# A change to a kernel

A Trainium2 kernel in raw Bass. Each change is traced through the code before it is run; then its result is given, and at the end why.

## The inputs

From the reference program:

~~~python
kernel_name = 'mk_vit_tower_d1_tok_img256_r4_30f2f9'
~~~

The reference program's inputs, by name, type and shape:

~~~text
x: float32 [4, 64, 64, 64]
L0_tok_qkv_w: float32 [192, 64]
L0_tok_qkv_b: float32 [192]
L0_tok_proj_w: float32 [64, 64]
L0_tok_proj_b: float32 [64]
L0_attn_W_dbc: float32 [64, 48]
L0_attn_W_dt: float32 [16, 64]
L0_attn_b_dt: float32 [64]
L0_attn_A_log: float32 [64, 16]
L0_attn_D: float32 [64]
L0_ffn_router_w: float32 [32, 64]
L0_ffn_router_b: float32 [32]
L0_ffn_W1: float32 [32, 64, 16]
L0_ffn_b1: float32 [32, 16]
L0_ffn_W2: float32 [32, 16, 64]
L0_ffn_b2: float32 [32, 64]
~~~

## The kernel

This version passes the check below. Parts that the changes do not touch are left out, as marked.

~~~python
from contextlib import ExitStack
import concourse.bass as bass
from concourse import mybir
F32 = mybir.dt.float32
I32 = mybir.dt.int32
BF16 = mybir.dt.bfloat16
ALU = mybir.AluOpType
ACT = mybir.ActivationFunctionType
AX = mybir.AxisListType
P = 128
C = 64
NH, HD = 8, 8
# ... lines 13 to 16 left out
SLOTS = BATCH * L // P
QUADS = SLOTS // 4
# ... lines 19 to 22 left out
NE, HID = 32, 16
BIG = 1e30
SCALE = float(HD) ** -0.5
LN_EPS = 1e-5
SCAN_EPS = 1e-12
TAIL = 64
BLK = 504
# ... lines 30 to 32 left out
K_IDENT = 0
# ... lines 34 to 44 left out
def vit_layer(nc, x, qkv_w, qkv_b, proj_w, proj_b, w_dbc, w_dt, b_dt, a_log, d_skip,
              router_w, router_b, w1, b1, w2, b2, consts, out):
    ctx = ExitStack()
    with ctx:
        def sb(name, shape, dt=F32):
            return ctx.enter_context(nc.sbuf_tensor(name, shape, dt))
        def sem(name):
            return ctx.enter_context(nc.semaphore(name))
        psum = ctx.enter_context(nc.psum_tensor("psum", [P, 8, 512], F32))
        banks = [psum[:, i, :] for i in range(8)]
        kc = sb("kc", [P, K_END])
        h_all = sb("h_all", [P, SLOTS, C])
# ... lines 57 to 67 left out
        ident = kc[:, K_IDENT:K_IDENT + P]
# ... lines 69 to 73 left out
        with ExitStack() as st1:
# ... lines 75 to 101 left out
            x_turned, x_even, x_odd = sem("x_turned"), sem("x_even"), sem("x_odd")
# ... lines 103 to 106 left out
            def copy_x(eng, op, n, *kind):
                rho, j, c4 = n // 8, n // 2 % 4, n % 2
                eng.wait_ge(x_turned, n + 1)
# ... lines 110 to 125 left out
            with nc.Block() as block:
# ... lines 127 to 140 left out
                def _(act):
# ... lines 142 to 148 left out
                    for n in range(0, 16, 2):
                        copy_x(act, act.activation, n, ACT.Copy).then_inc(x_even, 1)
# ... lines 151 to 158 left out
                def _(pool):
# ... lines 160 to 168 left out
                    for qk in range(2):
                        for eta in range(2):
# ... lines 171 to 177 left out
                            pool.tensor_tensor(dst[0], part(w_qkv_t), trig(K_COSR), ALU.mult).then_inc(rot_made, 1)
                            pool.tensor_tensor(dst[1], part(w_swap), trig(K_SINR), ALU.mult).then_inc(rot_made, 1)
# ... lines 180 to 190 left out
                def _(pe):
# ... lines 192 to 197 left out
                    pe.matmul(banks[3][:, 0:2], kc[0:C, K_PERM:K_PERM + P], b_raw[0:C, :], start=True, stop=True,
                              skip_group_check=True).then_inc(wt_done, 1)
                    pe.matmul(banks[1][:, 0:2], kc[C:P, K_PERM:K_PERM + P], b_raw[C:P, :], start=True, stop=True,
                              skip_group_check=True).then_inc(wt_done, 1)
                    pe.wait_ge(prep, 3)
                    for n in range(16):
# ... lines 204 to 210 left out
                        t.then_inc(x_turned, 1)
# ... lines 212 to 214 left out
                    pe.matmul(banks[3][:, 0:C], spread[:, :], w_ext[:, :], start=True, stop=True,
                              skip_group_check=True).then_inc(w_out_done, 1)
                    for half in range(2):
                        if half == 1:
                            pe.wait_ge(scan_in, 16 * 9)
                            pe.transpose(banks[0][0:RANK, 0:P], wd[:, 0:RANK], ident).then_inc(wdt_turned, 1)
# ... lines 221 to 238 left out
                def _(dve):
# ... lines 240 to 257 left out
                    for qk in range(2):
                        dve.tensor_scalar(rb_t[:, :], kc[:, K_COSC:K_COSC + 8], bqk[:, qk:qk + 1],
                                          SCALE if qk == 0 else 1.0, ALU.mult, ALU.mult).then_inc(prep, 1)
                        dve.tensor_scalar(rbias[:, qk, :], kc[:, K_SINC:K_SINC + 8], bqk_swap[:, qk:qk + 1],
                                          SCALE if qk == 0 else 1.0, ALU.mult, ALU.mult).then_inc(prep, 1)
                        done += 2
                        dve.wait_ge(prep, done)
                        dve.tensor_tensor(rbias[:, qk, :], rbias[:, qk, :], rb_t[:, :], ALU.add).then_inc(prep, 1)
# ... lines 266 to 268 left out
                    for n in range(1, 16, 2):
                        copy_x(dve, dve.tensor_copy, n).then_inc(x_odd, 1)
                        if n == 1:
                            dve.wait_ge(row_in, 32)
                            dve.tensor_copy(spread[0:C, 0:72].rearrange("p (n m) -> p n m", n=NH)[:, :, 0:HD],
                                            ident[0:C, 0:C].rearrange("p (n m) -> p n m", n=NH)).then_inc(spread_set, 1)
                            dve.tensor_copy(spread[0:C, HD:HD + 1], bv_col[:, :]).then_inc(spread_set, 1)
                            dve.tensor_copy(spread[C:C + 1, HD:HD + 1], ident[C:C + 1, C:C + 1]).then_inc(spread_set, 1)
# ... lines 277 to 279 left out
                    dve.tensor_reduce(nmean[:, :], w_out[:, 0:C], AX.X, ALU.add, negate=True).then_inc(mean_done, 1)
                    dve.wait_ge(mean_done, 2)
                    dve.scalar_tensor_tensor(w_out[:, C:P], nmean[:, :].broadcast_to([P, C]), 1.0 / C, w_out[:, 0:C],
                                             ALU.mult, ALU.add).then_inc(mean_done, 1)
                    for m in range(32):
                        dst, psum_in, bias, scale = copy_qk(dve, m, 1 - m % 2)
                        dve.tensor_scalar(dst, psum_in, scale, bias, ALU.mult, ALU.add).then_inc(qk_dve, 1)
# ... lines 287 to 295 left out
                    dve.tensor_scalar(a_neg[:, :], a_neg[:, :], -1.0, None, ALU.mult).then_inc(a_done, 1)
# ... lines 297 to 302 left out
def attention(nc, t):
    kc, h_all, xT, qkT, u_all, banks, psum = (t[n] for n in ("kc", "h_all", "xT", "qkT", "u_all", "banks", "psum"))
    w_v, w_out = t["w_v"], t["w_out"]
    ident = kc[:, K_IDENT:K_IDENT + P]
    with ExitStack() as ctx:
        def sb(name, shape, dt=F32):
            return ctx.enter_context(nc.sbuf_tensor(name, shape, dt))
# ... lines 310 to 321 left out
        o_t = sb("o_t", [72, 4 * P])
        xc = sb("xc", [P, 2, 4, C])
        sq = sb("sq", [P, 4, C])
        ssum = sb("ssum", [P, 4])
        var = sb("var", [P, 4])
        mhalf = sb("mhalf", [P, 4])
        rstd = sb("rstd", [P, 4])
        xh = sb("xh", [P, 4, C])
# ... lines 330 to 335 left out
        inv_done, o_done, proj_done = sem("inv_done"), sem("o_done"), sem("proj_done")
        o_turned, o_copied = sem("o_turned"), sem("o_copied")
        h_done, xc_done = sem("h_done"), sem("xc_done")
        sq_done, ssum_done, var_done = sem("sq_done"), sem("ssum_done"), sem("var_done")
        rstd_done, xh_done = sem("rstd_done"), sem("xh_done")
# ... lines 341 to 345 left out
        def live(i, lag):
            return 0 <= i - lag < QUADS
        def first(i, lag=0):
            return i - lag <= 0
        with nc.Block() as block:
            @block.sync
            def _(sp):
                def fetch(i, par):
# ... lines 354 to 356 left out
                    for eta in range(2):
                        for g in range(4):
                            a, b = 64 * eta + 16 * g, 32 * g + 16 * eta
                            sp.dma_start(raw[b:b + 16, par, :, :, :].rearrange("p q s k -> p q (s k)"),
                                         qkT[a:a + 16, :, bass.ds(i * 256, 256)]).then_inc(qk_staged[par], 16)
# ... lines 362 to 375 left out
            def _(pool):
# ... lines 377 to 389 left out
                def body(i, par):
                    if live(i, 3):
                        pool.wait_ge(var_done, i - 2)
                        pool.tensor_tensor(rstd[:, :], var[:, :], mhalf[:, :], ALU.pow).then_inc(rstd_done, 1)
# ... lines 394 to 396 left out
                        pool.tensor_tensor(xh[:, :, :], xc[:, 1 - par, :, :],
                                           rstd[:, :].unsqueeze(2).broadcast_to([P, 4, C]), ALU.mult
                                           ).then_inc(xh_done, 1)
                    if live(i, 2):
                        pool.wait_ge(xc_done, i - 1)
                        if not first(i, 2):
                            pool.wait_ge(ssum_done, i - 2)
                        pool.tensor_tensor(sq[:, :, :], xc[:, par, :, :], xc[:, par, :, :], ALU.mult
                                           ).then_inc(sq_done, 1)
# ... lines 406 to 409 left out
            def _(pe):
# ... lines 411 to 435 left out
                def products(i, par, f):
                    pe.wait_ge(prob_t_done, i * 4 + (2 * f + 2))
                    if f == 0:
                        pe.wait_ge(v_copied, i * 2 + 2)
                        if not first(i):
                            pe.wait_ge(o_done, i)
# ... lines 442 to 452 left out
                def turn_o(i):
                    pe.wait_ge(o_done, i + 1)
                    if not first(i):
                        pe.wait_ge(h_done, i)
# ... lines 457 to 460 left out
                    m.then_inc(o_turned, 1)
                def turn_u(i, now):
                    pe.wait_ge(xh_done, i + 1)
                    pe.wait_ge(o_done, min(now, QUADS))
# ... lines 465 to 479 left out
                def project(i):
                    pe.wait_ge(o_copied, i + 1)
# ... lines 482 to 505 left out
            def _(act):
# ... lines 507 to 509 left out
                def copy_t(i, f):
                    for half in range(2):
# ... lines 512 to 514 left out
                        act.activation(prob_t[:, f, 4 * half:4 * half + 4, :].rearrange("p j q -> p (j q)"),
                                       banks[4 + half][:, :], ACT.Copy).then_inc(prob_t_done, 1)
# ... lines 517 to 525 left out
                def copy_o(i):
                    act.wait_ge(o_turned, i + 1)
                    if not first(i):
                        act.wait_ge(proj_done, i)
                    act.activation(o_t[:, :], banks[7][0:72, :], ACT.Copy).then_inc(o_copied, 1)
                projected = banks[7].rearrange("p (s o d) -> p s o d", s=4, o=2)
                act.wait_ge(ones_set, 2)
                def body(i, par):
                    if live(i, 4):
# ... lines 535 to 537 left out
                        act.activation(raster(u_all, at), banks[6][:, 0:256].rearrange(
                            "p (k r x) -> p k r x", k=2, r=8), ACT.Copy).then_inc(u_copied, 1)
# ... lines 540 to 548 left out
                    if live(i, 1):
                        act.wait_ge(proj_done, i)
                        if not first(i, 2):
                            act.wait_ge(xh_done, i - 2)
                        act.activation(xc[:, 1 - par, :, :], projected[:, :, 1, :], ACT.Copy).then_inc(xc_done, 1)
                        act.activation(h_all[:, bass.ds(i * 4 - 4, 4), :], projected[:, :, 0, :], ACT.Copy
                                       ).then_inc(h_done, 1)
                steps(act, body)
            @block.vector
            def _(dve):
# ... lines 559 to 563 left out
                def lower(i, f):
                    sc = psum[:, 0:4, f * 256:f * 256 + 256].rearrange("p g (h k) -> p g h k", k=WIN)
                    dve.wait_ge(scores_done, i * 4 + 4)
                    dve.tensor_reduce(top[:, f, :].rearrange("p (g h) -> p g h", g=4), sc, AX.X, ALU.max).then_inc(top_done, 1)
# ... lines 568 to 573 left out
                def normalise(i):
# ... lines 575 to 578 left out
                    if not first(i):
                        dve.wait_ge(o_turned, i)
                    dve.tensor_tensor(o_st[:, :, :], pv, inv[:, :].unsqueeze(2).broadcast_to([P, 32, 9]), ALU.mult
                                      ).then_inc(o_done, 1)
                def body(i, par):
# ... lines 584 to 588 left out
                    if live(i, 2):
                        dve.wait_ge(sq_done, i - 1)
                        dve.tensor_reduce(ssum[:, :], sq[:, :, :], AX.X, ALU.add).then_inc(ssum_done, 1)
                        dve.wait_ge(ssum_done, i - 1)
                        dve.tensor_scalar(var[:, :], ssum[:, :], 1.0 / C, LN_EPS, ALU.mult, ALU.add
                                          ).then_inc(var_done, 1)
                steps(dve, body)
def raster(arr, at):
    a = arr[:, bass.ds(at, 7 * SIDE + 32)]
    return bass.AP(tensor=a.tensor, offset=a.offset, ap=[list(a.ap[0]), [16, 2], [SIDE, 8], [1, 16]],
                   dep_tracking_offset=a.dep_tracking_offset)
def scan_and_experts(nc, t, moe, out):
    with ExitStack() as ctx:
        def sb(name, shape, dt=F32):
            return ctx.enter_context(nc.sbuf_tensor(name, shape, dt))
        t["w1x"] = sb("w1x", [P, NE, HID])
        t["w2x"] = sb("w2x", [P, 4, C])
        t["b1c"] = sb("b1c", [P, 4])
# ... lines 607 to 610 left out
        t["rb_row"] = sb("rb_row", [P, NE])
# ... lines 612 to 614 left out
def selective_scan(nc, ctx, t, moe):
    router_w, router_b, w1, b1, w2, b2 = moe
    w1x, w2x, b1c, b2p, b2r, rwx, rb_row, rw = (
        t[n] for n in ("w1x", "w2x", "b1c", "b2p", "b2r", "rwx", "rb_row", "rw"))
    kc, psum, u, y, du, later, w_delta, wd, b_col, d_col, a_neg = (
        t[n] for n in ("kc", "psum", "u", "y", "du", "later", "w_delta", "wd", "b_col", "d_col", "a_neg"))
    ident = kc[:, K_IDENT:K_IDENT + P]
    def sb(name, shape, dt=F32):
        return ctx.enter_context(nc.sbuf_tensor(name, shape, dt))
    def sem(name):
        return ctx.enter_context(nc.semaphore(name))
    STEP = 1024
# ... lines 627 to 637 left out
    RING = 3
# ... lines 639 to 689 left out
    def rest(eng, mine, some, start, full, near, none=lambda states: None):
        with eng.If(some > 0):
            with eng.Fori(SLOW, NS) as n:
                start(n)
                is_far = eng.value_load(alive_n[0:1, bass.ds(n, 1)], min_val=0, max_val=P)
                is_near = eng.value_load(alive_n[0:1, bass.ds(n + NS, 1)], min_val=0, max_val=P)
# ... lines 696 to 706 left out
    with nc.Block() as block:
        @block.sync
        def _(sp):
# ... lines 710 to 712 left out
            for g in range(4):
                sp.dma_start(b1c[:, g:g + 1], b1[8 * g:8 * g + 8, :].rearrange("e (h o) -> (e h) o", o=1)
# ... lines 715 to 722 left out
        def _(pe):
# ... lines 724 to 740 left out
            pe.transpose(psum[:, 7, 0:NE], rw[:, :, :], kc[0:NE, 0:NE]).then_inc(rw_turned, 1)
# ... lines 742 to 770 left out
            def accumulate():
                pe.wait_ge(tail_prod, 4)
                for n in range(NS):
                    m = pe.matmul(psum[:, 7, 0:P], ident, tail_a[:, n * P:n * P + P], start=(n == 0), stop=(n == NS - 1))
# ... lines 775 to 805 left out
        def _(act):
# ... lines 807 to 870 left out
            def skipped(k):
                act.activation(block_of(y, k), block_of(u, k), ACT.Copy, scale=d_col[:, 0:1]).then_inc(y_set, 1)
# ... lines 873 to 903 left out
        def _(pool):
            pool.memset(later[:, L - 1:L], 0.0).then_inc(last_set, 1)
            pool.memset(later[:, 2 * L - 1:2 * L], 0.0).then_inc(last_set, 1)
            pool.tensor_tensor(wide[:, 0:NS], u_tail.unsqueeze(1).broadcast_to([P, NS, 2, TAIL]),
                               wd[:, RANK:RANK + NS].unsqueeze(2).unsqueeze(3).broadcast_to([P, NS, 2, TAIL]),
                               ALU.mult).then_inc(wide_b, 1)
# ... lines 910 to 924 left out
            def tail_argument(m):
# ... lines 926 to 928 left out
                pool.tensor_tensor(tail_a[:, m * 1024:m * 1024 + 1024].rearrange("p (n a t) -> p n a t", a=2, t=TAIL),
                                   a_neg[:, m * 8:m * 8 + 8].unsqueeze(2).unsqueeze(3).broadcast_to(wide_t),
                                   later_tail.unsqueeze(1).broadcast_to(wide_t), ALU.mult).then_inc(tail_arg, 1)
            def times_u(k):
                pool.wait_ge(suffix_done, k + 1)
                pool.tensor_tensor(du[:, part(k)], du[:, part(k)], u[:, part(k)], ALU.mult).then_inc(du_pool, 1)
            def tail_times(j):
                pool.wait_ge(tail_ln, j // 2 + 1)
                pool.wait_ge(du_pool, 2)
                pool.tensor_tensor(tail_a[:, piece(j)].rearrange("p (n a t) -> p n a t", a=2, t=TAIL),
                                   tail_a[:, piece(j)].rearrange("p (n a t) -> p n a t", a=2, t=TAIL),
                                   du_tail.unsqueeze(1).broadcast_to([P, 4, 2, TAIL]), ALU.mult).then_inc(tail_du, 1)
# ... lines 941 to 962 left out
            def duc(q, blk, r):
                pool.wait_ge(lnc_done, q + 1)
                pool.wait_ge(du_pool, CH)
                pool.tensor_tensor(cums[r], cums[r], block_of(du, blk), ALU.mult).then_inc(duc_done, 1)
            def add(q, blk):
# ... lines 968 to 971 left out
                pool.tensor_tensor(block_of(y, blk), block_of(y, blk), ratio, ALU.add).then_inc(y_added, 1)
            def tail_product(j):
                pool.wait_ge(tail_sum, j + 1)
                pool.wait_ge(tail_gain, j + 1)
                pool.tensor_tensor(tail_a[:, piece(j)], tail_a[:, piece(j)], tail_b[:, piece(j)], ALU.mult
# ... lines 977 to 979 left out
            with pool.If(alive_of[0][0] > 0):
                duc(0, 0, 0)
                for k in range(BLOCKS - 1):
                    duc(k + 1, k + 1, (k + 1) % RING)
                    add(k, k)
# ... lines 985 to 994 left out
            def kept_back():
                with pool.If(alive_of[0][1] > 0):
                    add(BLOCKS - 1, BLOCKS - 1)
            with pool.If(alive_of[1][0] > 0):
                duc(BLOCKS, 0, BLOCKS % RING)
                kept_back()
                for k in range(BLOCKS - 1):
                    duc(BLOCKS + k + 1, k + 1, (BLOCKS + k + 1) % RING)
                    add(BLOCKS + k, k)
                add(2 * BLOCKS - 1, BLOCKS - 1)
            with pool.Else():
                with pool.If(alive_of[1][1] > 0):
                    duc(BLOCKS, BLOCKS - 1, BLOCKS % RING)
                    kept_back()
                    add(BLOCKS, BLOCKS - 1)
# ... lines 1010 to 1014 left out
            def start(n):
# ... lines 1016 to 1018 left out
                pool.tensor_copy(a_n[:, :], a_neg[:, bass.ds(n, 1)]).then_inc(rep_staged, 1)
                pool.wait_ge(rep_staged, n * 5 + 1)
                for w, at in ((w_b[0], RANK), (w_c[0], RANK + NS)):
                    for b in range(2):
                        q = slice(64 * b, 64 * b + 64)
                        pool.tensor_copy(w[q, q], wd[q, bass.ds(n + at, 1)].to_broadcast([64, 64])
                                         ).then_inc(rep_staged, 1)
                pool.wait_ge(rep_staged, n * 5 + 5)
            def full(n):
                for k in range(BLOCKS):
                    duc(n * BLOCKS + k, k, k % RING)
                    add(n * BLOCKS + k, k)
            def near(n):
                duc(n * BLOCKS + (BLOCKS - 1), BLOCKS - 1, (BLOCKS - 1) % RING)
                add(n * BLOCKS + (BLOCKS - 1), BLOCKS - 1)
# ... lines 1034 to 1036 left out
        def _(dve):
            dve.memset(knee[:, :], KNEE).then_inc(knee_set, 1)
            dve.memset(rwx[:, :, :], 0.0).then_inc(rwx_zeroed, 1)
            dve.tensor_scalar(knee_b[:, :], b_col[:, :], -1.0, KNEE, ALU.mult, ALU.add).then_inc(knee_set, 1)
# ... lines 1041 to 1044 left out
            dve.tensor_tensor(wide[:, NS:2 * NS], u_tail.unsqueeze(1).broadcast_to([P, NS, 2, TAIL]),
                              wd[:, RANK + NS:RANK + 2 * NS].unsqueeze(2).unsqueeze(3).broadcast_to([P, NS, 2, TAIL]),
                              ALU.mult).then_inc(wide_c, 1)
            dve.wait_ge(unit_set, 1)
            def delta(k):
                dve.wait_ge(ln_done, k + 1)
                b = Z_BANK[k % 3]
                dve.scalar_tensor_tensor(du[:, part(k)], psum[:, b:b + 2, :].rearrange("p b n -> p (b n)"), b_col[:, 0:1],
                                         tmp(k), ALU.add, ALU.max).then_inc(delta_done, 1)
            def suffix(k):
# ... lines 1055 to 1058 left out
                first = 0.0
                if k >= 2:
                    dve.wait_ge(suffix_done, k - 1)
                    first = later[:, chunk(k) + STEP - 1:chunk(k) + STEP]
                dve.tensor_tensor_scan(backwards(later, at - 1, n), unit.to_broadcast([P, n]), backwards(du, at, n),
                                       first, ALU.mult, ALU.add).then_inc(suffix_done, 1)
            def tail_times_b(j):
                dve.wait_ge(tail_bc, j + 1)
                dve.wait_ge(tail_du, j + 1)
                dve.tensor_tensor(tail_a[:, piece(j)], tail_a[:, piece(j)], psum[:, WIDE_BANK[j], :], ALU.mult
                                  ).then_inc(tail_term, 1)
            def tail_run(j):
                dve.wait_ge(tail_term, j + 1)
                for at in (j * PIECE, j * PIECE + 2 * P):
                    m = dve.tensor_tensor_scan(tail_a[:, at:at + 2 * P], segments, tail_a[:, at:at + 2 * P], 0.0,
                                               ALU.mult, ALU.add)
                m.then_inc(tail_sum, 1)
            def tail_times_c(j):
                dve.wait_ge(tail_bc, j + 5)
                dve.wait_ge(tail_rec, 1)
                dve.tensor_tensor(tail_b[:, piece(j)], tail_b[:, piece(j)], psum[:, WIDE_BANK[j + 4], :], ALU.mult
                                  ).then_inc(tail_gain, 1)
            dve.tensor_scalar(carried, u_tail, d_col[:, 0:1], None, ALU.mult).then_inc(tail_y, 1)
# ... lines 1082 to 1091 left out
            dve.tensor_tensor(decay, a_neg[:, :].unsqueeze(1).broadcast_to([P, 2, NS]),
                              low.unsqueeze(2).broadcast_to([P, 2, NS]), ALU.mult).then_inc(rmin_done, 1)
# ... lines 1094 to 1100 left out
            for b in range(2):
                q = slice(64 * b, 64 * b + 64)
                dve.tensor_copy(rwx[q, b, :], psum[q, 7, 0:NE]).then_inc(rw_read, 1)
# ... lines 1104 to 1107 left out
            dve.tensor_reduce(alive_n[:, 2 * NS:2 * NS + 1], psum[0:1, 7, NS + SLOW:2 * NS], AX.X, ALU.max
# ... lines 1109 to 1127 left out
            def body(q, r, fresh):
# ... lines 1129 to 1131 left out
                dve.tensor_tensor(a, a, psum[:, 0:2, 0:BLK], ALU.mult).then_inc(term_done, 1)
                dve.wait_ge(term_done, q + 1)
                for half in range(HALVES):
                    first = 0.0 if fresh else cums[(r - 1) % RING][:, half, BLK - 1:BLK]
                    m = dve.tensor_tensor_scan(a[:, half, :], unit.to_broadcast([P, BLK]), a[:, half, :],
                                               first, ALU.mult, ALU.add)
# ... lines 1138 to 1142 left out
                dve.tensor_tensor(ratio, a, psum[:, 5:7, 0:BLK], ALU.mult).then_inc(ratio_done, 1)
                dve.wait_ge(ratio_done, q + 1)
                dve.wait_ge(c_done, q + 1)
                dve.tensor_tensor(ratio, ratio, psum[:, 2:4, 0:BLK], ALU.mult).then_inc(out_done, 1)
# ... lines 1147 to 1150 left out
            def carry(n, r):
                dve.wait_ge(tail_y, n * 2 + 1)
                for half in range(HALVES):
                    g = tail_b[:, n * P + half * TAIL:n * P + half * TAIL + TAIL] if isinstance(n, int) else (
                        tail_b[:, bass.ds(n * P + half * TAIL, TAIL)])
                    dve.scalar_tensor_tensor(carried[:, half, :], g, cums[r][:, half, BLK - 1:BLK], carried[:, half, :],
                                             ALU.mult, ALU.add).then_inc(tail_y, 1)
# ... lines 1158 to 1194 left out
            dve.wait_ge(y_tail_set, 1)
            dve.tensor_tensor(y_tail, y_tail, psum[:, 7, 0:P].rearrange("p (a t) -> p a t", a=2), ALU.add
                              ).then_inc(y_tail_set, 1)
def backwards(arr, at, n):
    ap = arr[:, at + n - 1:at + n]
    return bass.AP(tensor=ap.tensor, offset=ap.offset, ap=[list(ap.ap[0]), [-1, n]])
def store_quad(eng, out, src, i, done):
    at = i // 2 * 512 + i % 2 * 32 + i // 16 * L
    flat = out.rearrange("b t d -> (b t) d")
    for k in range(2):
        for b2 in range(2):
            a = flat[bass.ds(at + (k * 16 + b2 * L), 1), :]
            dst = bass.AP(tensor=a.tensor, offset=a.offset, ap=[[SIDE * C, 8], [C, 16], [1, C]],
                          dep_tracking_offset=a.dep_tracking_offset)
            eng.dma_start(dst, src[:, 2 * k + b2, :]).then_inc(done, 16)
def experts(nc, ctx, t, out):
    kc, psum, y, h_all, w1x, w2x, b1c, b2p, rwx, rb_row = (
        t[n] for n in ("kc", "psum", "y", "h_all", "w1x", "w2x", "b1c", "b2p", "rwx", "rb_row"))
    ident = kc[:, K_IDENT:K_IDENT + P]
    def sb(name, shape, dt=F32):
        return ctx.enter_context(nc.sbuf_tensor(name, shape, dt))
    def sem(name):
        return ctx.enter_context(nc.semaphore(name))
    off = sb("off", [P, NE, HID], BF16)
    ident_b = sb("ident_b", [P, P], BF16)
    y_st = sb("y_st", [P, 2, P])
    h_seen = sb("h_seen", [P, 1])
    nsum = sb("m_nsum", [P, 4])
    xc = sb("m_xc", [P, 4, C])
    sq = sb("m_sq", [P, 4, C])
    ssum = sb("m_ssum", [P, 4])
    var = sb("m_var", [P, 4])
# ... lines 1227 to 1233 stand in the diff
    best_rank = sb("best_rank", [P, 4])
    mark = sb("mark", [P, 4, 3, NE], BF16)
    mark_t = sb("mark_t", [96, 2, 2 * P], BF16)
    hid = sb("hid", [P, 4, 4 * P])
    o_t = sb("m_o_t", [P, 2, P])
    out_st = sb("out_st", [P, 4, C])
    power_set, masks_set = sem("m_power_set"), sem("masks_set")
    y_staged, y_turned, h_done = sem("y_staged"), sem("y_turned"), sem("m_h_done")
    nsum_done, xc_done, sq_done, ssum_done = sem("m_nsum_done"), sem("m_xc_done"), sem("m_sq_done"), sem("m_ssum_done")
    var_done, rstd_done, xh_done = sem("m_var_done"), sem("m_rstd_done"), sem("m_xh_done")
    x_turned, x_copied, logits_done, lg_done = sem("m_x_turned"), sem("m_x_copied"), sem("logits_done"), sem("lg_done")
    best_done, eq_done, rank_done, chosen = sem("best_done"), sem("eq_done"), sem("rank_done"), sem("chosen")
    mark_turned, mark_copied = sem("mark_turned"), sem("mark_copied")
    x_half = sem("x_half")
    hid_done, relu_act, relu_dve = sem("hid_done"), sem("relu_act"), sem("relu_dve")
    o_done, o_copied, o_turned = sem("m_o_done"), sem("m_o_copied"), sem("m_o_turned")
# ... lines 1250 to 1256 stand in the diff
            body(i)
    def live(i, lag):
        return not isinstance(i, int) or 0 <= i - lag < QUADS
    def first(i, lag=0):
        return isinstance(i, int) and i - lag <= 0
    with nc.Block() as block:
        @block.sync
        def _(sp):
            with sp.Fori(0, QUADS) as i:
                sp.wait_ge(out_made, i + 1)
                store_quad(sp, out, out_st[:, :, :], i, stored)
            sp.wait_ge(stored, QUADS * 64)
        @block.gpsimd
        def _(pool):
            pool.memset(mhalf[:, :], -0.5).then_inc(power_set, 1)
            pool.tensor_copy(ident_b[:, :], ident).then_inc(masks_set, 1)
            pool.tensor_scalar(off[:, :, :], kc[:, K_EYE:K_EYE + NE].unsqueeze(2).to_broadcast([P, NE, HID]),
                               1.0, BIG, ALU.subtract, ALU.mult).then_inc(masks_set, 1)
            pool.wait_ge(power_set, 1)
            def body(i):
                if not live(i, 0):
                    return
                pool.wait_ge(xc_done, i + 1)
                pool.tensor_tensor(sq[:, :, :], xc[:, :, :], xc[:, :, :], ALU.mult).then_inc(sq_done, 1)
                pool.wait_ge(var_done, i + 1)
                pool.tensor_tensor(rstd[:, :], var[:, :], mhalf[:, :], ALU.pow).then_inc(rstd_done, 1)
                pool.wait_ge(rstd_done, i + 1)
                if not first(i):
                    pool.wait_ge(x_turned, i)
                pool.tensor_tensor(xh[:, :, :], xc[:, :, :], rstd[:, :].unsqueeze(2).broadcast_to([P, 4, C]),
                                   ALU.mult).then_inc(xh_done, 1)
            steps(pool, body)
        @block.tensor
        def _(pe):
            def mask(g):
                r = slice(32 * (g % 3), 32 * (g % 3) + 32)
# ... lines 1293 to 1338 stand in the diff
                    if not first(i, 2):
                        pe.wait_ge(o_copied, i - 2)
# ... lines 1341 to 1347 stand in the diff
                            pe.wait_ge(relu_act, i * 3 + (min(g, 2) - 5))
                        for b in range(2):
                            m = pe.matmul(psum[64 * b:64 * b + 64, 6, 0:256], w2x[:, g, :],
                                          hid[:, g, 256 * b:256 * b + 256], start=False, stop=(g == 3),
# ... lines 1352 to 1372 stand in the diff
            def relu(i, g):
# ... lines 1374 to 1394 stand in the diff
                    if not first(i, 2):
# ... lines 1396 to 1414 stand in the diff
                    dve.tensor_tensor(h, h, psum[:, 0, 0:256].rearrange("p (s d) -> p s d", s=4), ALU.add
                                      ).then_inc(h_done, 1)
                    dve.wait_ge(h_done, i + 1)
                    dve.memset(h_seen[:, :], 0.0)
                    dve.tensor_reduce(nsum[:, :], h, AX.X, ALU.add, negate=True).then_inc(nsum_done, 1)
                    dve.wait_ge(nsum_done, i + 1)
                    if not first(i):
# ... lines 1422 to 1449 stand in the diff
                    if not first(i, 1):
                        dve.wait_ge(mark_turned, i - 1)
# ... lines 1452 to 1464 stand in the diff
        'L0_ffn_router_b', 'L0_ffn_W1', 'L0_ffn_b1', 'L0_ffn_W2', 'L0_ffn_b2']
def constants():
    import numpy as np
    k = np.zeros((P, K_END), np.float32)
    k[:, K_IDENT:K_IDENT + P] = np.eye(P)
    p = np.arange(P)
    d = p % 4
    c = (p // 16 % 4 * 2 + p % 8 // 4) * 8 + p // 64 * 4 + d
    k[c, K_PERM + p] = 1.0
    k[C + (c ^ 1), K_PERM + p] = 1.0
    freq = (1.0 / 10000.0 ** (np.arange(0, 4, 2, dtype=np.float32) / 4)).astype(np.float32)
    ang = np.arange(8, dtype=np.float32)[:, None] * freq
    cos, sin = np.cos(ang).astype(np.float32), np.sin(ang).astype(np.float32)
    cos4 = np.repeat(cos, 2, axis=1)
    sin4 = np.stack([-sin, sin], axis=-1).reshape(8, 4)
    k[:, K_COSC:K_COSC + 8] = cos4[:, d].T
    k[:, K_SINC:K_SINC + 8] = sin4[:, d].T
    k[:, K_COSR:K_COSR + 32] = cos4.reshape(-1)
    k[:, K_SINR:K_SINR + 32] = sin4.reshape(-1)
    k[p, K_HEAD + p % 8 // 4] = 1.0
    k[:, K_REV:K_REV + NE] = NE - np.arange(NE)
    seg = np.ones((8, TAIL), np.float32)
    seg[:, 0] = 0.0
    k[:, K_SEG:K_SEG + 8 * TAIL] = seg.reshape(-1)
    k[p, K_EYE + p % NE] = 1.0
    for w in range(2):
        k[:, K_WIN + w] = p // 8 % 2 == w
    return k
def kernel(**inputs):
    import numpy as np
    import concourse.bacc as bacc
    from concourse.bass_utils import run_bass_kernel_spmd
# ... lines 1497 to 1508 left out
~~~

## The check

Each version is built for the chip and then run in the instruction-level simulator with its race detector on. The run must end, and the outputs must be finite and agree with the reference within bounds. A version can fail by a data race, a semaphore race, a deadlock, NaN or inf, wrong values, a read of memory that it has not written, or a refusal by the build. The simulator fills memory that was never written with NaN and refuses most reads of bytes that still belong to an earlier tile. The race detector takes semaphore waits and drains, with what follows from them, as order. Queue order serves between TensorE's matmuls and transposes, except in the row-tile case below; on another engine it does not order a compute instruction's write after an earlier compute instruction's read, whatever the distance. It also counts as data races, when nothing orders them, two engines on one PSUM bank and 32-partition quadrant, reads included; two matmuls from different row tiles of one tiling mode into one bank and quadrant; and two Pool instructions in which different Q7 cores both read or both write the same 16 partitions, the cores being counted from each operand's start partition. A wait on an engine's compute instruction covers its earlier compute instructions. Most reads of SBUF or PSUM bytes last written under another tensor's name are refused, padding included.

## Change 1, to the kernel above

~~~diff
--- before.py
+++ after.py
@@ -1227,7 +1227,7 @@
     mhalf = sb("m_mhalf", [P, 4])
     rstd = sb("m_rstd", [P, 4])
     xh = sb("m_xh", [P, 4, C])
-    x_t = sb("x_t", [P, 2, P])
+    x_t = sb("x_t", [P, 2, 2, P])
     lg = sb("lg", [P, 4, NE])
     best = sb("best", [P, 4])
     rank = sb("rank", [P, 4, NE])
@@ -1250,7 +1250,7 @@
     out_made, stored = sem("out_made"), sem("stored")
     LAST = QUADS + 2
     HID_BANK = (4, 5, 7, 3)
-    MARK_BANK = (1, 2)
+    OUT_ORDER = (0, 2, 1, 3)
     X_PARTS = ((0, 0), (1, 1), (2, 0), (3, 1), (1, 0), (0, 1), (3, 0), (2, 1))
     def steps(eng, body):
         for i in range(LAST + 1):
@@ -1293,46 +1293,63 @@
                 pe.matmul(psum[:, HID_BANK[g], :], off[r, g * 8:g * 8 + 8, :],
                           mark_t[r, :, :].rearrange("p b q -> p (b q)"), start=False, stop=True,
                           skip_group_check=True, tile_position=(32 * (g % 3), 0)).then_inc(hid_done, 1)
-            def x_part(g, b, start):
+            def x_part(i, g, b, start):
                 q = slice(64 * b, 64 * b + 64)
                 for c in range(2):
                     m = pe.matmul(psum[64 * c:64 * c + 64, HID_BANK[g], 256 * b:256 * b + 256],
                                   w1x[q, g * 8 + 4 * c:g * 8 + 4 * c + 4, :],
-                                  x_t[q, :, :].rearrange("p k t -> p (k t)"), start=start, stop=False,
+                                  x_t[q, i % 2, :, :].rearrange("p k t -> p (k t)"), start=start, stop=False,
                                   skip_group_check=True)
                     m.then_inc(x_half, 1)
             def body(i):
+                if live(i, 0):
+                    pe.wait_ge(y_staged, i + 1)
+                    if not first(i, 4):
+                        pe.wait_ge(out_made, i - 3)
+                    for n in range(2):
+                        m = pe.transpose(psum[:, 0, n * P:n * P + P], y_st[:, n, :], ident)
+                    m.then_inc(y_turned, 1)
                 if live(i, 2):
+                    pe.wait_ge(x_copied, i - 1)
+                    for g, b in X_PARTS[:4]:
+                        x_part(i - 2, g, b, True)
+                    if first(i, 2):
+                        pe.wait_ge(masks_set, 1)
+                    pe.wait_ge(chosen, i - 1)
+                    if not first(i, 2):
+                        pe.wait_ge(mark_copied, i - 2)
+                    for s in range(4):
+                        if s == 3:
+                            pe.wait_ge(x_half, i * 16 - 24)
+                        m = pe.matmul(psum[0:96, 2, s % 2 * 256 + s // 2 * P:s % 2 * 256 + s // 2 * P + P],
+                                      mark[:, s, :, :].rearrange("p j e -> p (j e)"), ident_b[:, :],
+                                      start=True, stop=True, skip_group_check=True)
+                    m.then_inc(mark_turned, 1)
+                if live(i, 3):
+                    pe.wait_ge(o_copied, i - 2)
+                    pe.wait_ge(h_done, min(i + 1, QUADS))
+                    for n in range(2):
+                        m = pe.transpose(psum[:, 0, 256 + n * P:256 + n * P + P], o_t[:, n, :], ident)
+                    m.then_inc(o_turned, 1)
+                if live(i, 1):
+                    pe.wait_ge(xh_done, i)
+                    if not first(i, 1):
+                        pe.wait_ge(lg_done, i - 1)
+                    for n in range(2):
+                        m = pe.transpose(psum[:, 1, n * P:n * P + P], xh[:, 2 * n:2 * n + 2, :], ident)
+                    m.then_inc(x_turned, 1)
+                if live(i, 2):
+                    for g, b in X_PARTS[4:]:
+                        x_part(i - 2, g, b, False)
                     if first(i, 2):
                         pe.wait_ge(masks_set, 2)
                     pe.wait_ge(mark_copied, i - 1)
                     for g in range(4):
                         mask(g)
                 if live(i, 1):
-                    pe.wait_ge(xh_done, i)
-                    if not first(i, 1):
-                        pe.wait_ge(mark_copied, i - 1)
-                    for n in range(2):
-                        m = pe.transpose(psum[:, 1, n * P:n * P + P], xh[:, 2 * n:2 * n + 2, :], ident)
-                    m.then_inc(x_turned, 1)
-                if not first(i) and live(i, 1):
-                    pe.wait_ge(h_done, i)
-                if not first(i, 3):
-                    pe.wait_ge(out_made, i - 3)
-                if live(i, 3):
-                    pe.wait_ge(o_copied, i - 2)
-                    for n in range(2):
-                        m = pe.transpose(psum[:, 0, 256 + n * P:256 + n * P + P], o_t[:, n, :], ident)
-                    m.then_inc(o_turned, 1)
-                if live(i, 0):
-                    pe.wait_ge(y_staged, i + 1)
-                    for n in range(2):
-                        m = pe.transpose(psum[:, 0, n * P:n * P + P], y_st[:, n, :], ident)
-                    m.then_inc(y_turned, 1)
-                if live(i, 1):
                     pe.wait_ge(x_copied, i)
                     for k in range(2):
-                        m = pe.matmul(psum[:, 2, 256 + k * 2 * NE:256 + k * 2 * NE + 2 * NE], x_t[:, k, :],
+                        m = pe.matmul(psum[:, 1, 256 + k * 2 * NE:256 + k * 2 * NE + 2 * NE], x_t[:, (i - 1) % 2, k, :],
                                       rwx[:, :, :], start=True, stop=True, skip_group_check=True)
                     m.then_inc(logits_done, 1)
                 if live(i, 2):
@@ -1341,7 +1358,7 @@
                     for b in range(2):
                         pe.matmul(psum[64 * b:64 * b + 64, 6, 0:256], b2p[:, :], mark_t[:, b, :],
                                   start=True, stop=False, skip_group_check=True)
-                    for g in range(4):
+                    for g in OUT_ORDER:
                         if g == 2:
                             pe.wait_ge(relu_dve, i - 1)
                         else:
@@ -1352,21 +1369,6 @@
                                           skip_group_check=True)
                             if g == 3:
                                 m.then_inc(o_done, 1)
-                if live(i, 1):
-                    for g, b in X_PARTS[:4]:
-                        x_part(g, b, True)
-                    if first(i, 1):
-                        pe.wait_ge(masks_set, 1)
-                    pe.wait_ge(chosen, i)
-                    for s in range(4):
-                        if s == 3:
-                            pe.wait_ge(x_half, i * 16 - 8)
-                        m = pe.matmul(psum[0:96, MARK_BANK[s % 2], s // 2 * P:s // 2 * P + P],
-                                      mark[:, s, :, :].rearrange("p j e -> p (j e)"), ident_b[:, :],
-                                      start=True, stop=True, skip_group_check=True)
-                    m.then_inc(mark_turned, 1)
-                    for g, b in X_PARTS[4:]:
-                        x_part(g, b, False)
             steps(pe, body)
         @block.scalar
         def _(act):
@@ -1374,21 +1376,26 @@
                 act.wait_ge(hid_done, i * 4 + (g - 7))
                 act.activation(hid[:, g, :], psum[:, HID_BANK[g], :], ACT.Relu, bias=b1c[:, g:g + 1]
                                ).then_inc(relu_act, 1)
+            def stage_y(i):
+                act.activation(y_st[:, :, :].rearrange("p k (r x) -> p k r x", r=8),
+                               raster(y, i // 2 * 512 + i % 2 * 32), ACT.Copy).then_inc(y_staged, 1)
+            stage_y(0)
             def body(i):
-                if live(i, 0):
-                    if not first(i):
-                        act.wait_ge(y_turned, i)
-                    act.activation(y_st[:, :, :].rearrange("p k (r x) -> p k r x", r=8),
-                                   raster(y, i // 2 * 512 + i % 2 * 32), ACT.Copy).then_inc(y_staged, 1)
+                if live(i, -1):
+                    act.wait_ge(y_turned, i + 1)
+                    stage_y(i + 1)
+                if live(i, 2):
+                    act.wait_ge(mark_turned, i - 1)
+                    act.activation(mark_t[:, :, :].rearrange("p b q -> p (b q)"), psum[0:96, 2, :], ACT.Copy
+                                   ).then_inc(mark_copied, 1)
+                if live(i, 1):
+                    act.wait_ge(x_turned, i)
+                    act.activation(x_t[:, (i - 1) % 2, :, :].rearrange("p k t -> p (k t)"), psum[:, 1, 0:256], ACT.Copy
+                                   ).then_inc(x_copied, 1)
                 if live(i, 2):
                     if not first(i, 2):
                         act.wait_ge(o_done, i * 2 - 4)
                     relu(i, 0)
-                if live(i, 1):
-                    act.wait_ge(x_turned, i)
-                    act.activation(x_t[:, :, :].rearrange("p k t -> p (k t)"), psum[:, 1, 0:256], ACT.Copy
-                                   ).then_inc(x_copied, 1)
-                if live(i, 2):
                     relu(i, 1)
                     relu(i, 3)
                     act.wait_ge(o_done, i * 2 - 2)
@@ -1396,19 +1403,10 @@
                         act.wait_ge(o_turned, i - 2)
                     act.activation(o_t[:, :, :].rearrange("p k t -> p (k t)"), psum[:, 6, 0:256], ACT.Copy
                                    ).then_inc(o_copied, 1)
-                if live(i, 1):
-                    act.wait_ge(mark_turned, i)
-                    act.activation(mark_t[:, :, :], psum[0:96, 1:3, 0:256], ACT.Copy).then_inc(mark_copied, 1)
             steps(act, body)
         @block.vector
         def _(dve):
             def body(i):
-                if live(i, 2):
-                    dve.wait_ge(hid_done, i * 4 - 5)
-                    if not first(i, 2):
-                        dve.wait_ge(o_done, i * 2 - 4)
-                    dve.tensor_scalar(hid[:, 2, :], psum[:, HID_BANK[2], :], b1c[:, 2:3], 0.0, ALU.add, ALU.max
-                                      ).then_inc(relu_dve, 1)
                 if live(i, 0):
                     h = h_all[:, bass.ds(i * 4, 4), :]
                     dve.wait_ge(y_turned, i + 1)
@@ -1422,28 +1420,38 @@
                         dve.wait_ge(xh_done, i)
                     dve.scalar_tensor_tensor(xc[:, :, :], nsum[:, :].unsqueeze(2).broadcast_to([P, 4, C]),
                                              1.0 / C, h, ALU.mult, ALU.add).then_inc(xc_done, 1)
+                if live(i, 3):
+                    dve.wait_ge(o_turned, i - 2)
+                    if not first(i, 3):
+                        dve.wait_ge(stored, i * 64 - 192)
+                    dve.scalar_tensor_tensor(out_st[:, :, :], psum[:, 0, 256:512].rearrange("p (s d) -> p s d", s=4),
+                                             0.0, h_all[:, bass.ds(i * 4 - 12, 4), :], ALU.max, ALU.add
+                                             ).then_inc(out_made, 1)
+                if live(i, 0):
+                    dve.wait_ge(sq_done, i + 1)
+                    dve.tensor_reduce(ssum[:, :], sq[:, :, :], AX.X, ALU.add).then_inc(ssum_done, 1)
+                    dve.wait_ge(ssum_done, i + 1)
+                    dve.tensor_scalar(var[:, :], ssum[:, :], 1.0 / C, LN_EPS, ALU.mult, ALU.add
+                                      ).then_inc(var_done, 1)
+                if live(i, 2):
+                    dve.wait_ge(hid_done, i * 4 - 5)
+                    if not first(i, 2):
+                        dve.wait_ge(o_done, i * 2 - 4)
+                    dve.tensor_scalar(hid[:, 2, :], psum[:, HID_BANK[2], :], b1c[:, 2:3], 0.0, ALU.add, ALU.max
+                                      ).then_inc(relu_dve, 1)
                 if live(i, 1):
                     dve.wait_ge(logits_done, i)
-                    dve.tensor_tensor(lg[:, :, :], psum[:, 2, 256:256 + 4 * NE].rearrange("p (s e) -> p s e", s=4),
+                    dve.tensor_tensor(lg[:, :, :], psum[:, 1, 256:256 + 4 * NE].rearrange("p (s e) -> p s e", s=4),
                                       rb_row[:, :].unsqueeze(1).broadcast_to([P, 4, NE]), ALU.add).then_inc(lg_done, 1)
                     dve.wait_ge(lg_done, i)
                     dve.tensor_reduce(best[:, :], lg[:, :, :], AX.X, ALU.max).then_inc(best_done, 1)
                     dve.wait_ge(best_done, i * 2 - 1)
                     dve.tensor_tensor(rank[:, :, :], lg[:, :, :], best[:, :].unsqueeze(2).broadcast_to([P, 4, NE]),
                                       ALU.is_equal).then_inc(eq_done, 1)
-                if live(i, 0):
-                    dve.wait_ge(sq_done, i + 1)
-                    dve.tensor_reduce(ssum[:, :], sq[:, :, :], AX.X, ALU.add).then_inc(ssum_done, 1)
-                if live(i, 1):
                     dve.wait_ge(eq_done, i)
                     dve.tensor_tensor(rank[:, :, :], rank[:, :, :],
                                       kc[:, K_REV:K_REV + NE].unsqueeze(1).broadcast_to([P, 4, NE]), ALU.mult
                                       ).then_inc(rank_done, 1)
-                if live(i, 0):
-                    dve.wait_ge(ssum_done, i + 1)
-                    dve.tensor_scalar(var[:, :], ssum[:, :], 1.0 / C, LN_EPS, ALU.mult, ALU.add
-                                      ).then_inc(var_done, 1)
-                if live(i, 1):
                     dve.wait_ge(rank_done, i)
                     dve.tensor_reduce(best_rank[:, :], rank[:, :, :], AX.X, ALU.max).then_inc(best_done, 1)
                     dve.wait_ge(best_done, i * 2)
@@ -1452,13 +1460,6 @@
                     dve.tensor_tensor(mark[:, :, :, :], rank[:, :, :].unsqueeze(2).broadcast_to([P, 4, 3, NE]),
                                       best_rank[:, :].unsqueeze(2).unsqueeze(3).broadcast_to([P, 4, 3, NE]), ALU.is_equal
                                       ).then_inc(chosen, 1)
-                if live(i, 3):
-                    dve.wait_ge(o_turned, i - 2)
-                    if not first(i, 3):
-                        dve.wait_ge(stored, i * 64 - 192)
-                    dve.scalar_tensor_tensor(out_st[:, :, :], psum[:, 0, 256:512].rearrange("p (s d) -> p s d", s=4),
-                                             0.0, h_all[:, bass.ds(i * 4 - 12, 4), :], ALU.max, ALU.add
-                                             ).then_inc(out_made, 1)
             steps(dve, body)
 _INS = ['x', 'L0_tok_qkv_w', 'L0_tok_qkv_b', 'L0_tok_proj_w', 'L0_tok_proj_b', 'L0_attn_W_dbc',
         'L0_attn_W_dt', 'L0_attn_b_dt', 'L0_attn_A_log', 'L0_attn_D', 'L0_ffn_router_w',
~~~

### Trace

1. Hunks in the diff's order.
 - `x_t` becomes `[P, 2, 2, P]`: two slots, 1 KiB more per partition.
 - `MARK_BANK` goes and `OUT_ORDER = (0, 2, 1, 3)` comes.
 - PE body: `x_part` takes `i` and reads `x_t[q, i % 2]`. The order becomes y transposes (bank 0, columns 0:256), first x parts and mark matmuls of quad i-2 (now bank 2), o transposes (bank 0, 256:512), x transposes (bank 1), remaining x parts, masks, logits (now bank 1, 256:384), output matmuls (bank 6). The waits on `h_done`, `out_made`, `mark_copied`, `chosen`, `x_half` and `lg_done` are moved or altered.
 - The output loop uses `OUT_ORDER`, and the trailing x-part and mark block is removed.
 - ACT: `stage_y(0)` runs before the loop and `stage_y(i + 1)` inside it. The mark copy moves to lag 2 and reads bank 2; the `x_t` copy is slotted.
 - DVE: relu of group 2 moves after the h, out and variance work. The out block moves up, and `lg` is read from bank 1.

2. Trip structure. `steps` shows `for i in range(LAST + 1): body(i)`, so every `i` is a Python integer and `first` is decided at build time.

3. `x_t` slots. ACT body i writes slot `(i - 1) % 2`. At i=1 it is slot 0. PE body 1 logits read `(1 - 1) % 2` = 0, and PE body 2 calls `x_part(0, ...)`, slot 0. ACT body 2 writes slot 1; ACT body 3 writes slot 0 again after `act.wait_ge(x_turned, 3)`. That increment belongs to PE body 3. All x parts of quad 0 stand in PE body 2, earlier on the queue, and a wait on an engine's compute instruction covers its earlier compute instructions. This closes.

4. Mark layout. Old: bank `s % 2`, column `s // 2 * P`, copied to `mark_t[:, s%2, s//2*P]`. New: column `s % 2 * 256 + s // 2 * P` of bank 2, copied as 512 flat columns. For s=3 that is 384, which is `mark_t[:, 1, 128:256]` in both. The values agree. Each of the four matmuls has `start=True`; the Trainium skill's PSUM page says such a start clears bits and leaves data, so the earlier columns survive.

5. Mark handshakes. PE body 2 waits `chosen >= 1`, made by DVE body 1. DVE body 2 overwrites `mark` after `mark_turned >= 1`, made by PE body 2. ACT body 2 makes `mark_copied` 1, and the masks of PE body 2 wait for 1. ACT body 3 rewrites `mark_t` after `mark_turned >= 2`, in PE body 3, behind the masks and `b2p` reads of body 2. No cycle appears. At the end, PE body QUADS+1 waits `chosen >= QUADS`, produced by DVE body QUADS.

6. `x_half` counts. The increment is inside the loop over `c`, so each part gives 2 and each body 16. PE body 2 waits for 2*16-24 = 8 after four parts, which is exactly 8; body 3 waits for 24 = 16+8. This also orders (1,1), row tile 64 in bank 5, before (1,0), row tile 0 in bank 5. The other crossed pairs are covered in the same way.

7. Output order. `relu_act` waits at i=2 are 1, 2, 3 for g = 0, 1, 3, matching ACT's order 0, 1, 3. Group 3 stays last, so `stop` and `o_done` keep their meaning. The group-2 wait is `relu_dve >= i - 1`: 1 at body 2, 2 at body 3.

8. Bank 1. x transposes of body i wait `lg_done >= i - 1`, which covers DVE's read of the earlier logits. Logits wait `x_copied >= i`, which covers ACT's read of columns 0:256. Bank 1 closes.

9. Bank 0, y transposes after the out read. Is body 4 open, since `first(4, 4)` is true and the `out_made` wait is skipped? DVE body 3 reads bank 0 for `out_made` 1, then issues relu with `relu_dve` 2. PE body 3 waits `relu_dve >= 2` in its output loop, so body 4 follows that read. The skipped wait is harmless, by that line.

10. Bank 0, y transposes after the h read. DVE body i does `dve.wait_ge(y_turned, i + 1)` and then reads `psum[:, 0, 0:256]` into `h`, incrementing `h_done`. What holds PE body i+1 from writing those columns? The old code had `if not first(i) and live(i, 1): pe.wait_ge(h_done, i)` before the y transposes. That wait is gone. The new `h_done` wait is inside `if live(i, 3)`, and it stands after the y transposes of its own body.

11. Trip i=0 to i=1 by hand. PE body 0 waits `y_staged >= 1`, transposes twice into bank 0, and raises `y_turned` to 1. Its other blocks are not live. PE body 1 begins with `pe.wait_ge(y_staged, 2)`; `first(1, 4)` is true, so there is no `out_made` wait. It then transposes into `psum[:, 0, 0:128]` and `psum[:, 0, 128:256]`. `y_staged` 2 comes from ACT body 0, which waits only `y_turned >= 1` and copies from `y` in SBUF. DVE body 0 is released by the same `y_turned >= 1`. No edge leads from its bank 0 read to ACT's copy or to PE body 1's transposes. `pe.wait_ge(xh_done, 1)`, which would cover the DVE read, comes only afterwards on PE.

12. Trip i=2. PE body 1 waited on `xh_done` 1 and `x_copied` 1. The first follows DVE body 0; the second comes from ACT after PE's own transposes. DVE body 1 reads bank 0 after `y_turned >= 2`, and PE body 2 writes it after `y_staged >= 3`, which ACT gives after `y_turned >= 2`. This pair is unordered too.

13. Trip i=3 and the middle. PE body 2 waits `relu_dve >= 1`. In DVE body 2 the relu comes after the h read, so PE body 3 is ordered behind it. The same chain holds for every later body. The hole is confined to the ramp, bodies 1 and 2, before the lag-2 output loop has its wait.

14. Could the o transposes hide another hole? Body 3 waits `h_done >= 4` before writing 256:512, and `min(i + 1, QUADS)` keeps the tail reachable. The preceding out read is covered as in step 9. `y_st` is rewritten only after `y_turned >= i + 1`. These close.

15. Weighing. Indices, layouts and counts of the new pipeline agree, and no cycle was found. The fault is the lost `h_done` order in the first trips: PE body 1's y transposes write bank 0 on all partitions, over the same bytes DVE body 0 reads, with both sides released by `y_turned` 1. The PSUM page asks for a semaphore guard by bank and quadrant between engines, and here none exists on any schedule. Wrong sums could follow on an unlucky timing, but the race detector should meet the unordered pair first. The forecast is a data race on PSUM bank 0 between TensorE's transpose and VectorE's read.

Verdict before the run: it fails with a data race (chance of passing: 4 in 100).

### Result

The version failed with a data race.

~~~text
PsumBankConflict: PSUM bank conflict (core 0): PE WRITE(psum) and the earlier DVE READ(psum) both use PSUM bank 0, partitions 0-31, and nothing orders them: the earlier instruction is DVE instruction #431 and engine PE is only synchronized with DVE instructions through #430.
Prior Instruction I-10962 : DVE TensorTensor wait:S[y_turned]>=1 out=[dt.float32@h_all_set:[[8192, 128], [1, 256]]] in=[dt.float32@h_all_set:[[8192, 128], [1, 256]], dt.float32@psum_set:[[4096, 128], [1, 256]]] op=AluOpType.add  update:S[m_h_done]++1
Current Instruction I-8570 :  PE Matmult wait:S[y_staged]>=2 out=[dt.float32@psum_set:[[4096, 128], [1, 128]]] in=[dt.float32@kc_set:[[916, 128], [1, 128]], dt.float32@y_st_set:[[256, 128], [1, 128]]] start_tensor_calc=True stop_tensor_calc=True is_transpose=True tile_size=(128, 128) tile_position=(0, 0) 
~~~

## Trying a fix

Steps 10 to 12 found this fault. DVE TensorTensor I-10962, released by y_turned 1, reads bank 0; PE I-8570, body 1's transpose, waits only y_staged 2. DVE #431 is past PE's known #430. The transposes need h_done back.

~~~diff
--- before.py
+++ after.py
@@ -1305,4 +1305,6 @@
                 if live(i, 0):
                     pe.wait_ge(y_staged, i + 1)
+                    if not first(i):
+                        pe.wait_ge(h_done, i)
                     if not first(i, 4):
                         pe.wait_ge(out_made, i - 3)
~~~

DVE body i-1 raises h_done to i with its bank 0 read, so body i's y transposes follow that read, bodies 1 and 2 included. DVE body i-1 needs only y_turned i and work of PE bodies up to i-1, so no cycle appears. The later wait for i + 1 keeps its place, and no count or space changes. The risk left is a second conflict hidden behind the first, perhaps in a left-out line; the printed banks 1 to 7 look ordered. Chance of passing: 88 in 100.

The patched version passed the check.

The pass confirms that the restored `h_done` wait closes the reported pair; the patched version was not run on a chip. It cures the fault and gives up only the overlap of the y transposes with the previous h read, no part of the change. From body 3 the wait repeats order that `relu_dve` gives. The forecast's "needs only `y_turned` i and work of PE bodies" is too narrow: DVE's queue also waits for Pool's `sq_done` and the store's `stored`.

## Why change 1 failed

The deciding rule is that two engines may not use one PSUM bank and quadrant without order, which the check states. Before the change, `if not first(i) and live(i, 1): pe.wait_ge(h_done, i)` stood ahead of the y transposes. The Trainium skill's PSUM page says the hardware does not arbitrate: an overlap raises `PSUM_COLLISION` and spoils reads. The write also replaces bytes DVE still needs, so a chip is exposed (not run).

The trace in hindsight. The forecast was right, and for the real cause; steps 10, 11 and 12 decide the case and hold. One detail is wrong: step 4 gives the old mark bank as `s % 2`, if its "Old" is read so, but the removed line wrote bank `MARK_BANK[s % 2]`, which is 1 or 2. The columns, the target in `mark_t` and the step's conclusion are right. Recounted: `x_half` waits of 8 and 24, `relu_act` 1, 2, 3 at i=2, and the hole in bodies 1 and 2 only.

Step 9's skipped `out_made` wait at i=4 is closed by the code through `relu_dve` 2. The patched version keeps that skip, and its `h_done` wait for 4 covers DVE body 3's h read but not the out read behind it, so the pass bears the step out. The patched version also keeps the new layouts, slots and counts, so the simulator accepts those closings. The body 2 pair of step 12 was not named by the message (not run separately). No deciding step rested on left-out lines.

To carry over. When a PE write to a PSUM bank is moved earlier in a pipelined body, recheck that some wait still orders every other engine's last access to that bank and quadrant, read or write, before it, and walk the first trips by hand, because waits in later-lag blocks do not exist there yet.
